# Modulated retention block with group norm and quantised feed-forward projection

A Trainium2 kernel in raw Bass, and a series of changes to it. Each change is traced through the code, then its result is given.

The kernel handles 2048 tokens as 16 tiles of 128, in 8 groups of two tiles. Each engine runs its own instruction stream, and numbered semaphores order every exchange between engines. The second half projects each group into PSUM, and `keep_x2` on Scalar copies it to an `X2` slot. Vector takes the norm statistics (`ln2`, `shift`), Pool takes the inverse root (`ln2_root`), and `normed_x`, `modulate` and `add_shift` produce `Z`, `ZC` and `H2`. Vector then finds a scale per row, Scalar quantises into `U`, PE transposes and multiplies, and `finish` adds the residual held in `XB`; these buffers are small rings whose slots are reused under semaphore counts.

## The inputs

The reference program's inputs, by name, type and shape:

~~~text
L0_attn_x: float32 [1, 2048, 128]
L0_attn_w_qkv: float32 [384, 128]
L0_attn_w_gated: float32 [128, 128]
L0_attn_w_proj: float32 [128, 128]
L0_attn_gn_weight: float32 [128]
L0_attn_gn_bias: float32 [128]
L0_ffn_weight_q: int8 [128, 128]
L0_ffn_weight_scale: float32 [128]
L0_ffn_bias: float32 [128]
L0_c: float32 [1, 128]
L0_wmod: float32 [128, 768]
~~~

## The kernel

This version passes the check below. Parts that the changes do not touch are left out, as marked.

~~~python
from contextlib import ExitStack
import numpy as np
import concourse.bass as bass
from concourse import mybir
F32 = mybir.dt.float32
BF16 = mybir.dt.bfloat16
I32 = mybir.dt.int32
ALU = mybir.AluOpType
ACT = mybir.ActivationFunctionType
AX = mybir.AxisListType
P = 128
T = 2048
C = 128
H, D = 16, 8
L = 32
NJ = P // L
NG = H // NJ
TILES = T // P
GT = 2
GROUPS = TILES // GT
GW = GT * P
NC = GW // L
EARLY = 4
SLOTS = NC + 1
LN_EPS = 1e-5
Q_EPS = 1e-6
Q_MAX = 127.0
ROUND = 12582912.0
WIDTHS = dict(ident=P, ropec=TILES * 2 * D, ropes=TILES * 2 * D, mask=P, qdec=L, vdec=H, jmask=NJ, kmask=L,
# ... lines 30 to 34 left out
CONSTS = _n
def constants():
# ... lines 37 to 39 left out
    t = np.arange(T, dtype=np.float32)
    angle = (t[:, None] * inv_freq[None, :]).astype(np.float32).astype(np.float64)
    scale = ((half + 0.4 * D) / (1.4 * D))[None, :].astype(np.float64) ** ((t - T // 2) / 512.0)[:, None]
    cos, sin = np.cos(angle), np.sin(angle)
    def table(first, second):
        return np.concatenate([first, second], axis=1)
    ropec = np.stack([table(cos * scale, cos * scale), table(cos / scale, cos / scale)], axis=1)
    ropes = np.stack([table(-sin * scale, sin * scale), table(-sin / scale, sin / scale)], axis=1)
    by_tile = lambda a: a.reshape(TILES, P, 2 * D).transpose(1, 0, 2).reshape(P, TILES * 2 * D)
    p = np.arange(P)
    pos = np.arange(L)
    head_of = p // D
    j, s = p // L, p % L
    head = NJ * np.arange(NG)[None, :] + j[:, None]
    mask = (pos[None, None, :] >= s[:, None, None]) * gamma[head][:, :, None] ** (-float(L)) * D ** -0.5
    c = {
        "ident": np.eye(P),
        "ropec": by_tile(ropec),
        "ropes": by_tile(ropes),
        "mask": mask.reshape(P, P),
        "qdec": gamma[head_of][:, None] ** pos[None, :],
        "vdec": gamma[None, :] ** (L - p % L)[:, None],
        "jmask": (head_of % NJ)[:, None] == np.arange(NJ)[None, :],
        "kmask": ((head_of % NJ)[:, None] == (pos // D)[None, :]) * D ** -0.5,
        "decay": np.where(np.arange(SLOTS)[None, :] == 0, 0.0, gamma[head_of][:, None] ** float(L)),
        "heads": (head_of[:, None] == head_of[None, :]) / -float(D),
    }
    return np.concatenate([np.asarray(c[k], np.float32) for k in WIDTHS], axis=1)
def build(nc, x, wqkv, wgate, wproj, gnw, gnb, wq8, wscale, fbias, cvec, wmod, consts, out):
    with ExitStack() as ctx:
        def sb(name, shape, dt=F32):
            return ctx.enter_context(nc.sbuf_tensor(name, shape, dt))
        def sem(name):
            return ctx.enter_context(nc.semaphore(name))
        X = sb("X", [P, TILES, C])
        K = sb("K", [P, CONSTS])
# ... lines 76 to 96 left out
        gscale = sb("gscale", [P, C])
        gbias = sb("gbias", [P, C])
        wf0 = sb("wf0", [C, C])
        wf = sb("wf", [C, C])
# ... lines 101 to 107 left out
        XN = sb("XN", [P, 2, GT, C])
        HT = sb("HT", [C, GROUPS, GW])
        SG = sb("SG", [C, T])
        T1 = sb("T1", [P, 2, 2 * C])
        T2 = sb("T2", [P, 2, 2 * C])
        QK = sb("QK", [P, 2, GT, 2 * C])
        VD = sb("VD", [P, 2, GT, C])
        QG = sb("QG", [C, 2, NG, GW])
        KX = sb("KX", [C, 2, NC, NJ, L])
        VX = sb("VX", [P, 2, NC, NG, L])
        VB = sb("VB", [P, 2, GT, NJ, C])
        AM = sb("AM", [P, 3, NJ * P])
        KV = sb("KV", [C, 2, L, SLOTS])
        SC = sb("SC", [C, 2, L, SLOTS])
        DEC = sb("DEC", [C, L, SLOTS])
        Y = sb("Y", [C, T])
        SGY = sb("SGY", [C, T])
        gst = sb("gst", [C, GROUPS, 6])
        gmv = sb("gmv", [C, 2])
        ghead = sb("ghead", [C, 2])
        nmw = sb("nmw", [C, 1])
        WpW = sb("WpW", [C, C])
        WpB = sb("WpB", [C, C])
        WpN = sb("WpN", [C, C])
        WA = sb("WA", [C, C])
        WB = sb("WB", [C, C])
        gsq = sb("gsq", [C, 1])
        gve = sb("gve", [C, 1])
        grs = sb("grs", [C, 1])
        X2 = sb("X2", [P, 4, GT, C])
        XB = sb("XB", [P, 6, GT, C])
        st2 = sb("st2", [P, TILES, 6])
        mv2 = sb("mv2", [P, TILES, 2])
        ve2 = sb("ve2", [P, TILES])
        rs2 = sb("rs2", [P, TILES])
        nb2 = sb("nb2", [P, TILES])
        Z = sb("Z", [P, 2, GT, C])
        ZC = sb("ZC", [P, 2, GT, C])
        H2 = sb("H2", [P, 3, GT, C])
        am = sb("am", [P, TILES])
        xs = sb("xs", [P, TILES])
        rx = sb("rx", [P, TILES])
        U = sb("U", [P, 2, GT, C])
        rbias = sb("rbias", [P, 2])
        XQ = sb("XQ", [C, 2, GW], BF16)
        OUT = sb("OUT", [P, 4, GT, C])
        def bank(name):
            return ctx.enter_context(nc.psum_tensor(name, [P, 512], F32))
        pH = bank("pH")
        pQ = [bank("pQ0"), bank("pQ1")]
        pR = bank("pR")
        pK = bank("pK")
        pA = [bank("pA0"), bank("pA1")]
        pY = bank("pY")
        pP = [pA[0], pA[1], pY, pH]
        pU = [pR, pK]
        pF = [pQ[0], pQ[1]]
        pT = [pA[0], pA[1]]
        pL = [pY, pH]
        x_loaded = [sem(f"x_loaded{g}") for g in range(GROUPS)]
        consts_loaded = sem("consts_loaded")
        ident_loaded = sem("ident_loaded")
        mod_loaded = sem("mod_loaded")
        mod_rows_loaded = sem("mod_rows_loaded")
        weights_loaded = sem("weights_loaded")
        out_weights_loaded = sem("out_weights_loaded")
        dve_set = sem("dve_set")
        qg_zeroed, vb_zeroed, vx_zeroed = sem("qg_zeroed"), sem("vb_zeroed"), sem("vx_zeroed")
        silu_ready, silu_rows = sem("silu_ready"), sem("silu_rows")
        mod_psum, mcol_ready, mrow_ready = sem("mod_psum"), sem("mcol_ready"), sem("mrow_ready")
        mod_step = sem("mod_step")
        gates_ready = sem("gates_ready")
        ln1_stats, ln1_mv, ln1_ve, ln1_rstd = sem("ln1_stats"), sem("ln1_mv"), sem("ln1_ve"), sem("ln1_rstd")
        xn_ready, ht_psum, ht_ready = sem("xn_ready"), sem("ht_psum"), sem("ht_ready")
        qkv_psum, qkv_read = sem("qkv_psum"), sem("qkv_read")
        g_psum, g_ready = sem("g_psum"), sem("g_ready")
        rope_parts, qk_ready, vd_ready = sem("rope_parts"), sem("qk_ready"), sem("vd_ready")
        qt_psum, kt_psum, kx_ready = sem("qt_psum"), sem("kt_psum"), sem("kx_ready")
        qg_first, qg_ready = sem("qg_first"), sem("qg_ready")
        warm_zeroed = sem("warm_zeroed")
        vb_loaded = [sem("vb_loaded0"), sem("vb_loaded1")]
        vx_ready = sem("vx_ready")
        kv_psum, kv_ready, states_ready = sem("kv_psum"), sem("kv_ready"), sem("states_ready")
        a_psum, a_ready, y_partial = sem("a_psum"), sem("a_ready"), sem("y_partial")
        y_psum, y_ready, gn_stats = sem("y_psum"), sem("y_ready"), sem("gn_stats")
        gn_step, gn_psum, gn_ve, gn_rstd = sem("gn_step"), sem("gn_psum"), sem("gn_ve"), sem("gn_rstd")
        gate_ready, prep_step, gated_y = sem("gate_ready"), sem("prep_step"), sem("gated_y")
        wa_ready, wb_ready = sem("wa_ready"), sem("wb_ready")
        proj_psum, x2_ready = sem("proj_psum"), sem("x2_ready")
        xb_ready = sem("xb_ready")
        ln2_stats, ln2_mv, ln2_ve, ln2_rstd = sem("ln2_stats"), sem("ln2_mv"), sem("ln2_ve"), sem("ln2_rstd")
        nb2_ready = sem("nb2_ready")
        z_ready, zc_ready, h2_ready = sem("z_ready"), sem("zc_ready"), sem("h2_ready")
        amax_ready, xs_ready, rx_ready = sem("amax_ready"), sem("xs_ready"), sem("rx_ready")
        u_ready, u_psum, xq_ready = sem("u_ready"), sem("u_psum"), sem("xq_ready")
# ... lines 203 to 209 left out
        def _(sp):
            def load_x(g):
                sp.dma_start(X[:, GT * g:GT * g + GT, :], x_tiles[:, GT * g:GT * g + GT, :]).then_inc(x_loaded[g], 16)
            load_x(0)
            sp.dma_start(Cc[:], cvec).then_inc(mod_loaded, 16)
            sp.dma_start(Wmod[:, 0:2 * C], wmod[:, 0:2 * C]).then_inc(mod_loaded, 16)
            sp.dma_start(K[:, 0:P], consts[:, 0:P]).then_inc(ident_loaded, 16)
            sp.dma_start(Wqkv[:], wqkv).then_inc(weights_loaded, 16)
            load_x(1)
            sp.dma_start(K[:, P:CONSTS], consts[:, P:CONSTS]).then_inc(consts_loaded, 16)
            sp.dma_start(Wg[:], wgate).then_inc(weights_loaded, 16)
            load_x(2)
            sp.dma_start(Wmod[:, 2 * C:6 * C], wmod[:, 2 * C:6 * C]).then_inc(mod_rows_loaded, 16)
            for g in range(3, GROUPS):
                load_x(g)
            sp.dma_start(Wp[:], wproj).then_inc(out_weights_loaded, 16)
            sp.dma_start(W8[:], wq8).then_inc(out_weights_loaded, 16)
            sp.dma_start(Gn[:, 0:1], gnw).then_inc(out_weights_loaded, 16)
            sp.dma_start(Gn[:, 1:2], gnb).then_inc(out_weights_loaded, 16)
            sp.dma_start(Frow[:, 0, :], wscale.partition_broadcast(P)).then_inc(out_weights_loaded, 16)
            sp.dma_start(Frow[:, 1, :], fbias.partition_broadcast(P)).then_inc(out_weights_loaded, 16)
            def spread_v(g):
                b = g % 2
                sp.wait_ge(vd_ready, GT * (g + 1))
                if g >= 2:
                    sp.wait_ge(kv_psum, g - 1)
                for m in range(NJ):
                    rows = slice(L * m, L * m + L)
                    sp.dma_start(VB[rows, b, :, m, :], VD[rows, b, :, :]).then_inc(vb_loaded[b], 16)
            sp.wait_ge(vb_zeroed, 1)
            for g in range(GROUPS):
                spread_v(g)
            for g in range(GROUPS - 1):
                sp.wait_ge(out_ready, GT * (g + 1))
                sp.dma_start(out_tiles[:, GT * g:GT * g + GT, :], OUT[:, g % 4, :, :]).then_inc(out_stored[g % 4], 16)
            for i in range(GT):
                n = GT * (GROUPS - 1) + i
                sp.wait_ge(out_ready, n + 1)
                sp.dma_start(out_tiles[:, n, :], OUT[:, (GROUPS - 1) % 4, i, :]).then_inc(last_stored, 16)
            for b in range(4):
                sp.wait_ge(out_stored[b], 16 * ((GROUPS - 2 - b) // 4 + 1))
            sp.wait_ge(last_stored, 16 * GT)
        @block.gpsimd
        def _(pool):
# ... lines 254 to 257 left out
            def ln1_root(g):
                t = slice(GT * g, GT * g + GT)
                pool.wait_ge(ln1_mv, GT * (g + 1))
                pool.tensor_scalar(ve1[:, t], mv1[:, t, 1], LN_EPS, None, ALU.add).then_inc(ln1_ve, 1)
                pool.wait_ge(ln1_ve, g + 1)
                pool.tensor_tensor(rs1[:, t], ve1[:, t], expo[:], ALU.pow).then_inc(ln1_rstd, 1)
            def ln2_root(g):
                t = slice(GT * g, GT * g + GT)
                pool.wait_ge(ln2_ve, g + 1)
                pool.tensor_tensor(rs2[:, t], ve2[:, t], expo[:], ALU.pow).then_inc(ln2_rstd, 1)
            def add_rotations(g):
                for i in range(GT):
                    n = GT * g + i
                    pool.wait_ge(rope_parts, 2 * (n + 1))
                    if g >= 2:
                        pool.wait_ge(kv_psum, g - 1)
                    pool.tensor_tensor(QK[:, g % 2, i, :], T1[:, n % 2, :], T2[:, n % 2, :], ALU.add)\
                        .then_inc(qk_ready, 1)
            def gate_y(g):
                pool.wait_ge(y_ready, g + 1)
                pool.wait_ge(g_ready, g + 1)
                t = slice(GW * g, GW * g + GW)
                pool.tensor_tensor(SGY[:, t], Y[:, t], SG[:, t], ALU.mult).then_inc(gated_y, 1)
            def gated_weights():
                pool.wait_ge(gate_ready, 2)
                pool.tensor_tensor(gscale[:], Frow[:, 0, :], gate[:, 1, :], ALU.mult).then_inc(prep_step, 1)
                pool.tensor_tensor(WpG[:], Wp[:], gate[:, 0, :], ALU.mult).then_inc(prep_step, 1)
                pool.tensor_tensor(gbias[:], Frow[:, 1, :], gate[:, 1, :], ALU.mult).then_inc(gates_ready, 1)
                pool.wait_ge(prep_step, 1)
                pool.tensor_tensor(wf[:], wf0[:], gscale[:], ALU.mult).then_inc(prep_step, 1)
            def normed_weights():
                pool.wait_ge(prep_step, 2)
                pool.tensor_scalar(WpW[:], WpG[:], Gn[:, 0:1], None, ALU.mult).then_inc(gates_ready, 1)
                pool.tensor_scalar(WpB[:], WpG[:], Gn[:, 1:2], None, ALU.mult).then_inc(gates_ready, 1)
            def split_weights(k):
                part, rest, after = [(0, wf, wf1), (1, wf1, wf2), (2, wf2, None)][k]
                pool.wait_ge(prep_step, 3 + 2 * k)
                ins = pool.tensor_copy(wpart[:, part, :], rest[:])
                if after is None:
                    ins.then_inc(gates_ready, 1)
                else:
                    ins.then_inc(prep_step, 1)
                    pool.wait_ge(prep_step, 4 + 2 * k)
                    pool.tensor_tensor(after[:], rest[:], wpart[:, part, :], ALU.subtract).then_inc(prep_step, 1)
# ... lines 302 to 309 left out
            for g in range(GROUPS):
                if 1 <= g <= EARLY:
                    gate_y(g - 1)
                if g + 2 < GROUPS:
                    add_rotations(g + 2)
                if g + 4 < GROUPS:
                    ln1_root(g + 4)
                if g == 3:
                    gated_weights()
                if g == 4:
                    normed_weights()
                if g in (5, 6, 7):
                    split_weights(g - 5)
            pool.wait_ge(gn_ve, 1)
            pool.tensor_tensor(grs[:], gve[:], expo[:, 0:1], ALU.pow).then_inc(gn_rstd, 1)
            for g in range(EARLY, GROUPS):
                gate_y(g)
            def add_bias(g):
                if g >= 6:
                    pool.wait_ge(out_ready, GT * (g - 5))
                pool.tensor_tensor(XB[:, g % 6], X2[:, g % 4], gbias[:, None, :].to_broadcast([P, GT, C]),
                                   ALU.add).then_inc(xb_ready, 1)
            def add_shift(g):
                pool.wait_ge(zc_ready, g + 1)
                if g >= 3:
                    pool.wait_ge(u_ready, GT * (g - 2))
                pool.tensor_tensor(H2[:, g % 3], ZC[:, g % 2], mrow[:, 1:2, :].to_broadcast([P, GT, C]), ALU.add)\
                    .then_inc(h2_ready, 1)
            for g in range(GROUPS + 1):
                if 2 <= g:
                    add_shift(g - 2)
                if g < GROUPS:
                    ln2_root(g)
                if g >= 1:
                    add_bias(g - 1)
            add_shift(GROUPS - 1)
        @block.scalar
        def _(act):
            act.wait_ge(mod_loaded, 32)
            act.activation(silu_c[:], Cc[:], ACT.Silu).then_inc(silu_ready, 1)
            def norm_in(g):
                act.wait_ge(mcol_ready, 2)
                act.wait_ge(ht_psum, g + 1)
                act.activation(HT[:, g, :], pH[:, 0:GW], ACT.Identity, bias=mcol[:, 0:1], scale=mcol[:, 1:2])\
                    .then_inc(ht_ready, 1)
            def gate_in(g):
                act.wait_ge(g_psum, g + 1)
                act.activation(SG[:, GW * g:GW * g + GW], pH[:, GW:2 * GW], ACT.Silu).then_inc(g_ready, 1)
            def late_gates_in(k):
                act.wait_ge(g_psum, EARLY + 2 * (k + 1))
                t = GW * (EARLY + 2 * k)
                act.activation(SG[:, t:t + 2 * GW], pQ[k][:], ACT.Silu).then_inc(g_ready, 2)
            def spread_k(g):
                act.wait_ge(consts_loaded, 16)
                act.wait_ge(kt_psum, g + 1)
                if g >= 2:
                    act.wait_ge(a_psum, GT * (g - 1))
                for j in range(NJ):
                    act.activation(KX[:, g % 2, :, j, :], pK[:, 0:GW].rearrange("p (n t) -> p n t", t=L), ACT.Copy,
                                   scale=const["jmask"][:, j:j + 1])\
                        .then_inc(kx_ready, 1)
            def spread_v(g, chunks=range(NJ)):
                b = g % 2
                act.wait_ge(vx_zeroed, 1)
                act.wait_ge(vd_ready, GT * (g + 1))
                if g >= 2:
                    act.wait_ge(y_psum, g - 1)
                src = VD[:, b].rearrange("p i (q c) -> p i q c", q=NG)
                for m in chunks:
                    for j in range(NJ):
                        act.copy(VX[L * j:L * j + L, b, m::NJ, :, D * j:D * j + D],
                                 src[L * m:L * m + L, :, :, D * j:D * j + D]).then_inc(vx_ready, 1)
            def spread_q(g):
                act.wait_ge(qg_zeroed, 1)
                act.wait_ge(qt_psum, g + 1)
                if g >= 2:
                    act.wait_ge(y_psum, g - 1)
                for q in range(NG):
                    rows = slice(L * q, L * q + L)
                    act.copy(QG[rows, g % 2, q, :], pR[rows, 0:GW]).then_inc(qg_ready, 1)
            norm_in(0)
            norm_in(1)
            spread_v(0, range(NJ // 2))
            spread_k(0)
            gate_in(0)
            spread_v(0, range(NJ // 2, NJ))
            gate_in(1)
            spread_q(1)
            norm_in(2)
            spread_k(1)
            spread_v(1)
            gate_in(2)
            norm_in(3)
            for g in range(1, GROUPS):
                if g + 1 < GROUPS:
                    spread_q(g + 1)
                    spread_k(g + 1)
                    spread_v(g + 1)
                if g + 2 < EARLY:
                    gate_in(g + 2)
                if g + 3 < GROUPS:
                    norm_in(g + 3)
            def keep_x2(g):
                act.wait_ge(proj_psum, g + 1)
                if g >= 4:
                    act.wait_ge(xb_ready, g - 3)
                    act.wait_ge(zc_ready, g - 3)
                act.copy(X2[:, g % 4], pP[g % 4][:, 0:GW].rearrange("p (i c) -> p i c", i=GT)).then_inc(x2_ready, 1)
            def normed_x(g):
                act.wait_ge(nb2_ready, g + 1)
                if g >= 2:
                    act.wait_ge(zc_ready, g - 1)
                for i in range(GT):
                    n = GT * g + i
                    act.activation(Z[:, g % 2, i, :], X2[:, g % 4, i, :], ACT.Identity, bias=nb2[:, n:n + 1],
                                   scale=rs2[:, n:n + 1]).then_inc(z_ready, 1)
            def quantize(g):
                b = g % 2
                act.wait_ge(rx_ready, g + 1)
                if g >= 2:
                    act.wait_ge(u_psum, g - 1)
                for i in range(GT):
                    n = GT * g + i
                    act.activation(U[:, b, i, :], H2[:, g % 3, i, :], ACT.Identity, bias=rbias[:, 0:1],
                                   scale=rx[:, n:n + 1]).then_inc(u_ready, 1)
            def unbias_tile(i):
                act.wait_ge(u_psum, GROUPS - 1 + i + 1)
                act.activation(XQ[:, (GROUPS - 1) % 2, P * i:P * i + P], pT[i][:, 0:P], ACT.Identity,
                               bias=rbias[:, 1:2]).then_inc(xq_ready, 1)
            def unbias(g):
                b = g % 2
                act.wait_ge(u_psum, g + 1)
                if g >= 2:
                    act.wait_ge(ffn_psum, g - 1)
                act.activation(XQ[:, b, :], pU[b][:, 0:GW], ACT.Identity, bias=rbias[:, 1:2]).then_inc(xq_ready, 1)
            late_gates_in(0)
            act.wait_ge(gates_ready, 2)
            act.wait_ge(gn_rstd, 1)
            act.activation(WA[:], WpW[:], ACT.Copy, scale=grs[:]).then_inc(wa_ready, 1)
            late_gates_in(1)
            keep_x2(0)
            keep_x2(1)
            for g in range(1, GROUPS):
                if g >= 3:
                    quantize(g - 3)
                normed_x(g - 1)
                if g + 1 < GROUPS:
                    keep_x2(g + 1)
                if g >= 3:
                    unbias(g - 3)
            normed_x(GROUPS - 1)
            quantize(GROUPS - 3)
            quantize(GROUPS - 2)
            unbias(GROUPS - 3)
            quantize(GROUPS - 1)
            unbias(GROUPS - 2)
            for i in range(GT):
                unbias_tile(i)
        @block.vector
        def _(dve):
            def ln1(g):
                dve.wait_ge(x_loaded[g], 16)
                for i in range(GT):
                    n = GT * g + i
                    dve.bn_stats(st1[:, n, :], X[:, n, :]).then_inc(ln1_stats, 1)
                for i in range(GT):
                    n = GT * g + i
                    dve.wait_ge(ln1_stats, n + 1)
                    dve.bn_aggr(mv1[:, n, :], st1[:, n, :]).then_inc(ln1_mv, 1)
            def ln1_apply(g):
                dve.wait_ge(ln1_rstd, g + 1)
                if g >= 2:
                    dve.wait_ge(ht_psum, g - 1)
                for i in range(GT):
                    n = GT * g + i
                    dve.tensor_scalar(XN[:, g % 2, i, :], X[:, n, :], mv1[:, n, 0:1], rs1[:, n:n + 1],
                                      ALU.subtract, ALU.mult).then_inc(xn_ready, 1)
            ropec = const["ropec"].rearrange("p (n a d) -> p n a d", n=TILES, a=2)
            ropes = const["ropes"].rearrange("p (n a r i) -> p n a r i", n=TILES, a=2, r=2)
            def rope(g, i):
# ... lines 490 to 492 left out
                ps = pQ[n % 2]
                dve.wait_ge(qkv_psum, n + 1)
                if n >= 2:
                    dve.wait_ge(qk_ready, n - 1)
                dve.tensor_tensor(T1[:, n % 2, :].rearrange("p (a h d) -> p a h d", a=2, h=H),
                                  ps[:, 0:2 * C].rearrange("p (a h d) -> p a h d", a=2, h=H),
                                  ropec[:, n, :, None, :].to_broadcast([P, 2, H, D]), ALU.mult)\
                    .then_inc(rope_parts, 1)
                for a in range(2):
                    src = ps[:, C * a:C * a + C].rearrange("p (h r i) -> p h r i", h=H, r=2)
                    ins = dve.tensor_tensor(
                        T2[:, n % 2, C * a:C * a + C].rearrange("p (h r i) -> p h r i", h=H, r=2),
                        src[:, :, ::-1, :], ropes[:, n, a, None, :, :].to_broadcast([P, H, 2, D // 2]), ALU.mult)
                ins.then_inc(rope_parts, 1)
            def decay_v(g, i):
                b, n = g % 2, GT * g + i
                ps = pQ[n % 2]
                if i == 0 and g >= 2:
                    dve.wait_ge(vb_loaded[b], 16 * NJ * (g // 2))
                    dve.wait_ge(vx_ready, NJ * NJ * (g - 1))
                dve.tensor_tensor(VD[:, b, i, :].rearrange("p (h d) -> p h d", h=H),
                                  ps[:, 2 * C:3 * C].rearrange("p (h d) -> p h d", h=H),
                                  const["vdec"][:, :, None].to_broadcast([P, H, D]), ALU.mult)\
                    .then_inc(vd_ready, 1)
            def decay_y(g):
                dve.wait_ge(y_psum, g + 1)
                dve.tensor_tensor(Y[:, GW * g:GW * g + GW].rearrange("p (n t) -> p n t", t=L),
                                  pY[:, 0:GW].rearrange("p (n t) -> p n t", t=L),
                                  const["qdec"][:, None, :].to_broadcast([C, NC, L]), ALU.mult).then_inc(y_ready, 1)
            def states(g):
                b = g % 2
# ... lines 524 to 531 left out
                dve.tensor_tensor(KV[:, b, :, 1:SLOTS].rearrange("p e n -> p n e"),
                                  pR[:, GW:2 * GW].rearrange("p (n e) -> p n e", e=L),
                                  const["kmask"][:, None, :].to_broadcast([C, NC, L]), ALU.mult).then_inc(kv_ready, 1)
                dve.wait_ge(kv_ready, 2 * (g + 1))
                dve.tensor_tensor_scan(SC[:, b].rearrange("p e n -> p (e n)"), DEC[:].rearrange("p e n -> p (e n)"),
                                       KV[:, b].rearrange("p e n -> p (e n)"), 0.0, ALU.mult, ALU.add)\
                    .then_inc(states_ready, 1)
            def mask_scores(n):
                dve.wait_ge(a_psum, n + 1)
                if n >= 3:
                    dve.wait_ge(y_partial, n - 2)
                dve.tensor_tensor(AM[:, n % 3, :].rearrange("p (m t) -> p m t", m=NJ),
                                  pA[n % 2][:].rearrange("p (m t) -> p m t", m=NJ),
                                  const["mask"][:, None, :].to_broadcast([P, NJ, P]), ALU.mult).then_inc(a_ready, 1)
            def group_stats(g):
                dve.wait_ge(y_ready, g + 1)
                dve.bn_stats(gst[:, g, :], Y[:, GW * g:GW * g + GW]).then_inc(gn_stats, 1)
            def gates(k):
                raw = mrow[:, ::3, :]
# ... lines 551 to 554 left out
                elif k == 1:
                    dve.tensor_scalar(cb1[:], mrow[:, 2, :], 1.0, None, ALU.add)
                    dve.wait_ge(mod_step, 4)
                    dve.tensor_scalar(gate_big[:], gate_abs[:], 0.25, None, ALU.max).then_inc(mod_step, 1)
                else:
                    dve.wait_ge(mod_step, 5)
# ... lines 561 to 569 left out
            dve.tensor_copy(mcol[:, 0:1], pA[0][:, 0:1]).then_inc(mcol_ready, 1)
            dve.tensor_scalar(mcol[:, 1:2], pA[0][:, 1:2], 1.0, None, ALU.add).then_inc(mcol_ready, 1)
            ln1(1)
            dve.wait_ge(silu_ready, 1)
            dve.memset(silu_b[:], 1.0).then_inc(mod_step, 1)
            dve.wait_ge(mod_step, 1)
            dve.tensor_scalar(silu_b[:], silu_b[:], silu_c[:], None, ALU.mult).then_inc(silu_rows, 1)
            dve.wait_ge(consts_loaded, 16)
            dve.tensor_copy(DEC[:], const["decay"][:, None, :].to_broadcast([C, L, SLOTS])).then_inc(mod_step, 1)
            ln1_apply(1)
            for i in range(GT):
# ... lines 581 to 586 left out
            for q in range(NG):
                rows = slice(L * q, L * q + L)
                dve.tensor_copy(QG[rows, 0, q, :], pR[rows, 0:GW]).then_inc(qg_first, 1)
            for i in range(GT):
                rope(1, i)
# ... lines 592 to 627 left out
            dve.wait_ge(gn_step, 3)
            dve.tensor_scalar(gsq[:], ghead[:, 0:1], ghead[:, 0:1], LN_EPS, ALU.mult, ALU.subtract)\
                .then_inc(gn_step, 1)
            dve.tensor_tensor(nmw[:], ghead[:, 0:1], Gn[:, 0:1], ALU.mult).then_inc(gn_step, 1)
            dve.wait_ge(gn_step, 4)
            dve.scalar_tensor_tensor(gve[:], ghead[:, 1:2], -1.0, gsq[:], ALU.mult, ALU.subtract).then_inc(gn_ve, 1)
            dve.wait_ge(gn_step, 5)
            dve.wait_ge(gates_ready, 3)
            dve.tensor_scalar(WpN[:], WpG[:], nmw[:], None, ALU.mult).then_inc(gn_step, 1)
            dve.wait_ge(gn_step, 6)
            dve.wait_ge(gn_rstd, 1)
            dve.scalar_tensor_tensor(WB[:], WpN[:], grs[:], WpB[:], ALU.mult, ALU.add).then_inc(wb_ready, 1)
            def shift(g):
                t = slice(GT * g, GT * g + GT)
                dve.wait_ge(ln2_rstd, g + 1)
                dve.scalar_tensor_tensor(nb2[:, t], mv2[:, t, 0], -1.0, rs2[:, t], ALU.mult, ALU.mult)\
                    .then_inc(nb2_ready, 1)
            def ln2(g):
                dve.wait_ge(x2_ready, g + 1)
                for i in range(GT):
                    dve.bn_stats(st2[:, GT * g + i, :], X2[:, g % 4, i, :]).then_inc(ln2_stats, 1)
                for i in range(GT):
                    n = GT * g + i
                    dve.wait_ge(ln2_stats, n + 1)
                    dve.bn_aggr(mv2[:, n, :], st2[:, n, :]).then_inc(ln2_mv, 1)
                if g >= 1:
                    shift(g - 1)
                t = slice(GT * g, GT * g + GT)
                dve.wait_ge(ln2_mv, GT * (g + 1))
                dve.tensor_scalar(ve2[:, t], mv2[:, t, 1], LN_EPS, None, ALU.add).then_inc(ln2_ve, 1)
            def modulate(g):
                dve.wait_ge(z_ready, GT * (g + 1))
                if g >= 2:
                    dve.wait_ge(h2_ready, g - 1)
                dve.tensor_tensor(ZC[:, g % 2], Z[:, g % 2], cb1[:, None, :].to_broadcast([P, GT, C]), ALU.mult)\
                    .then_inc(zc_ready, 1)
            def finish(g, i):
                b, n = g % 2, GT * g + i
                dve.wait_ge(ffn_psum, g + 1)
                dve.wait_ge(xb_ready, g + 1)
                if g >= 4:
                    dve.wait_ge(out_stored[g % 4], 16)
                dve.scalar_tensor_tensor(OUT[:, g % 4, i, :], pF[b][:, P * i:P * i + P], xs[:, n:n + 1],
                                         XB[:, g % 6, i, :], ALU.mult, ALU.add).then_inc(out_ready, 1)
            def absmax(g):
                t = slice(GT * g, GT * g + GT)
                dve.wait_ge(h2_ready, g + 1)
                dve.tensor_reduce(am[:, t], H2[:, g % 3], AX.X, ALU.max, apply_absolute_value=True)\
                    .then_inc(amax_ready, 1)
            def scale(g):
                t = slice(GT * g, GT * g + GT)
                dve.wait_ge(amax_ready, g + 1)
                dve.tensor_scalar(xs[:, t], am[:, t], Q_EPS, 1.0 / Q_MAX, ALU.max, ALU.mult).then_inc(xs_ready, 1)
            def inverse(g):
                t = slice(GT * g, GT * g + GT)
                dve.wait_ge(xs_ready, g + 1)
                dve.reciprocal(rx[:, t], xs[:, t]).then_inc(rx_ready, 1)
            for g in range(GROUPS):
                ln2(g)
                if g >= 2:
                    absmax(g - 2)
                    if g >= 4:
                        finish(g - 4, 0)
                    scale(g - 2)
                    if g >= 4:
                        finish(g - 4, 1)
                    inverse(g - 2)
                if g >= 1:
                    modulate(g - 1)
            last = GROUPS - 1
            shift(last)
            absmax(last - 1)
            modulate(last)
            scale(last - 1)
            finish(last - 3, 0)
            inverse(last - 1)
            finish(last - 3, 1)
            absmax(last)
            scale(last)
            inverse(last)
            for g in range(last - 2, last):
                for i in range(GT):
                    finish(g, i)
            for i in range(GT):
                n = GT * last + i
                dve.wait_ge(ffn_psum, last + i + 1)
                dve.wait_ge(xb_ready, GROUPS)
                dve.wait_ge(out_stored[last % 4], 16)
                dve.scalar_tensor_tensor(OUT[:, last % 4, i, :], pL[i][:, 0:P], xs[:, n:n + 1],
                                         XB[:, last % 6, i, :], ALU.mult, ALU.add).then_inc(out_ready, 1)
        @block.tensor
        def _(pe):
            ident = const["ident"]
            def keep_warm(n):
                for _ in range(n):
                    pe.matmul(pA[1][:, 0:P], warm[:], warm[:], start=True, stop=True)
# ... lines 724 to 729 left out
            def transpose_x(g):
                pe.wait_ge(ident_loaded, 16)
                pe.wait_ge(xn_ready, GT * (g + 1))
                if g >= 1:
                    pe.wait_ge(ht_ready, g)
                if g >= 2:
                    pe.wait_ge(g_ready, min(g, EARLY))
                for i in range(GT):
                    ins = pe.transpose(pH[:, P * i:P * i + P], XN[:, g % 2, i, :], ident)
                ins.then_inc(ht_psum, 1)
            def project_qkv(g, i):
                n = GT * g + i
                pe.wait_ge(weights_loaded, 32)
                pe.wait_ge(ht_ready, g + 1)
                if n >= 2:
                    pe.wait_ge(vd_ready, n - 1)
                pe.matmul(pQ[n % 2][:, 0:3 * C], HT[:, g, P * i:P * i + P], Wqkv[:], start=True, stop=True)\
                    .then_inc(qkv_psum, 1)
            def q_spread(g):
                if g == 0:
                    pe.wait_ge(qg_first, NG)
                else:
                    pe.wait_ge(qg_ready, NG * g)
            def project_gate(g):
                pe.wait_ge(ht_ready, max(g + 1, 2))
                if g >= 1:
                    pe.wait_ge(g_ready, g)
                pe.matmul(pH[:, GW:2 * GW], Wg[:], HT[:, g, :], start=True, stop=True).then_inc(g_psum, 1)
            def late_gate(g):
                k, half = (g - EARLY) // 2, (g - EARLY) % 2
                pe.wait_ge(vd_ready, TILES)
                pe.matmul(pQ[k][:, GW * half:GW * half + GW], Wg[:], HT[:, g, :], start=True, stop=True)\
                    .then_inc(g_psum, 1)
            def transpose_qk(g):
# ... lines 764 to 777 left out
            def chunk_states(g):
                b = g % 2
                pe.wait_ge(vb_loaded[b], 16 * NJ * (g // 2 + 1))
                q_spread(max(g, 1))
                if g >= 1:
                    pe.wait_ge(kv_ready, 2 * g)
                for i in range(GT):
                    for q in range(NG):
                        ch = slice(L * q, L * q + L)
                        ins = pe.matmul(pR[ch, GW + P * i:GW + P * i + P], QK[:, b, i, C + L * q:C + L * q + L],
                                        VB[:, b, i, :, ch], start=True, stop=True)
                ins.then_inc(kv_psum, 1)
            def scores(g, i):
                b, n = g % 2, GT * g + i
                if n >= 2:
                    pe.wait_ge(a_ready, n - 1)
                for m in range(NJ):
                    t = slice(P * i + L * m, P * i + L * m + L)
                    ins = pe.matmul(pA[n % 2][:, P * m:P * m + P],
                                    KX[:, b, NJ * i + m, :, :].rearrange("p j s -> p (j s)"), QG[:, b, :, t],
                                    start=True, stop=True)
                ins.then_inc(a_psum, 1)
            def times_v(g, i):
                b, n = g % 2, GT * g + i
                pe.wait_ge(a_ready, n + 1)
                for m in range(NJ):
                    k = NJ * i + m
                    for q in range(NG):
                        ins = pe.matmul(pY[L * q:L * q + L, L * k:L * k + L], VX[:, b, k, q, :],
                                        AM[:, n % 3, P * m + L * q:P * m + L * q + L],
                                        start=(k == 0), stop=False, skip_group_check=True)
                ins.then_inc(y_partial, 1)
            def times_states(g, i):
                b = g % 2
                pe.wait_ge(states_ready, g + 1)
                for k in range(NJ * i, NJ * i + NJ):
                    for q in range(NG):
                        ins = pe.matmul(pY[L * q:L * q + L, L * k:L * k + L], SC[:, b, :, k],
                                        QG[:, b, q, L * k:L * k + L], start=False, stop=True, skip_group_check=True)
                if i == GT - 1:
                    ins.then_inc(y_psum, 1)
# ... lines 819 to 865 left out
            def residual(g):
                b = g % 4
                if g == 2:
                    pe.wait_ge(y_ready, GROUPS)
                if g == 3:
                    pe.wait_ge(ht_ready, GROUPS)
                if g >= 4:
                    pe.wait_ge(x2_ready, g - 3)
                pe.matmul(pP[b][:, 0:GW], ident, X[:, GT * g:GT * g + GT, :].rearrange("p i c -> p (i c)"),
                          start=True, stop=False, skip_group_check=True)
            def project_out(g):
                b = g % 4
                pe.wait_ge(gated_y, g + 1)
                for i in range(GT):
                    t = slice(GW * g + P * i, GW * g + P * i + P)
                    dst = pP[b][:, P * i:P * i + P]
                    pe.matmul(dst, SG[:, t], WB[:], start=False, stop=False, skip_group_check=True)
                    ins = pe.matmul(dst, SGY[:, t], WA[:], start=False, stop=True, skip_group_check=True)
                ins.then_inc(proj_psum, 1)
            def transpose_u(g):
                b = g % 2
                pe.wait_ge(u_ready, GT * (g + 1))
                if g >= 2:
                    pe.wait_ge(xq_ready, g - 1)
                for i in range(GT):
                    ins = pe.transpose(pU[b][:, P * i:P * i + P], U[:, b, i, :], ident)
                ins.then_inc(u_psum, 1)
            def feed_forward(g):
                b = g % 2
                pe.wait_ge(xq_ready, g + 1)
                if g >= 2:
                    pe.wait_ge(out_ready, GT * (g - 1))
                for i in range(GT):
                    for w in range(3):
                        ins = pe.matmul(pF[b][:, P * i:P * i + P], XQ[:, b, P * i:P * i + P], wpart[:, w, :],
                                        start=(w == 0), stop=(w == 2))
                ins.then_inc(ffn_psum, 1)
# ... lines 903 to 928 left out
            def transpose_tile(i):
                pe.wait_ge(u_ready, GT * (GROUPS - 1) + i + 1)
                pe.wait_ge(x2_ready, GROUPS)
                pe.transpose(pT[i][:, 0:P], U[:, (GROUPS - 1) % 2, i, :], ident).then_inc(u_psum, 1)
            def feed_forward_tile(i):
                pe.wait_ge(xq_ready, GROUPS - 1 + i + 1)
                for w in range(3):
                    ins = pe.matmul(pL[i][:, 0:P], XQ[:, (GROUPS - 1) % 2, P * i:P * i + P], wpart[:, w, :],
                                    start=(w == 0), stop=(w == 2))
                ins.then_inc(ffn_psum, 1)
# ... lines 939 to 943 left out
def kernel(**inputs):
# ... lines 945 to 965 left out
    args = [nc.dram_tensor(k, v.shape, mybir.dt.from_np(v.dtype), kind="ExternalInput").ap() for k, v in arrays.items()]
    out = nc.dram_tensor("out", (T, C), F32, kind="ExternalOutput").ap()
# ... lines 968 to 971 left out
~~~

## The check

Each version is built for the chip and then run in the instruction-level simulator with its race detector on. The run must end, and the outputs must be finite and agree with the reference within bounds. A version can fail by a data race (a PSUM bank conflict among them), a semaphore race, a deadlock, NaN or inf, wrong values, a read of memory that it has not written, or a refusal by the build. The simulator fills memory that was never written with NaN and refuses most reads of bytes that still belong to an earlier tile.

## Change 1, to the kernel above

This one passes the check and is taken as given; later changes start from it.

~~~diff
--- before.py
+++ after.py
@@ -134,7 +134,7 @@
         gsq = sb("gsq", [C, 1])
         gve = sb("gve", [C, 1])
         grs = sb("grs", [C, 1])
-        X2 = sb("X2", [P, 4, GT, C])
+        X2 = sb("X2", [P, 6, GT, C])
         XB = sb("XB", [P, 6, GT, C])
         st2 = sb("st2", [P, TILES, 6])
         mv2 = sb("mv2", [P, TILES, 2])
@@ -171,7 +171,6 @@
         mod_rows_loaded = sem("mod_rows_loaded")
         weights_loaded = sem("weights_loaded")
         out_weights_loaded = sem("out_weights_loaded")
-        dve_set = sem("dve_set")
         qg_zeroed, vb_zeroed, vx_zeroed = sem("qg_zeroed"), sem("vb_zeroed"), sem("vx_zeroed")
         silu_ready, silu_rows = sem("silu_ready"), sem("silu_rows")
         mod_psum, mcol_ready, mrow_ready = sem("mod_psum"), sem("mcol_ready"), sem("mrow_ready")
@@ -179,7 +178,7 @@
         gates_ready = sem("gates_ready")
         ln1_stats, ln1_mv, ln1_ve, ln1_rstd = sem("ln1_stats"), sem("ln1_mv"), sem("ln1_ve"), sem("ln1_rstd")
         xn_ready, ht_psum, ht_ready = sem("xn_ready"), sem("ht_psum"), sem("ht_ready")
-        qkv_psum, qkv_read = sem("qkv_psum"), sem("qkv_read")
+        qkv_psum = sem("qkv_psum")
         g_psum, g_ready = sem("g_psum"), sem("g_ready")
         rope_parts, qk_ready, vd_ready = sem("rope_parts"), sem("qk_ready"), sem("vd_ready")
         qt_psum, kt_psum, kx_ready = sem("qt_psum"), sem("kt_psum"), sem("kx_ready")
@@ -327,7 +326,7 @@
             def add_bias(g):
                 if g >= 6:
                     pool.wait_ge(out_ready, GT * (g - 5))
-                pool.tensor_tensor(XB[:, g % 6], X2[:, g % 4], gbias[:, None, :].to_broadcast([P, GT, C]),
+                pool.tensor_tensor(XB[:, g % 6], X2[:, g % 6], gbias[:, None, :].to_broadcast([P, GT, C]),
                                    ALU.add).then_inc(xb_ready, 1)
             def add_shift(g):
                 pool.wait_ge(zc_ready, g + 1)
@@ -335,14 +334,17 @@
                     pool.wait_ge(u_ready, GT * (g - 2))
                 pool.tensor_tensor(H2[:, g % 3], ZC[:, g % 2], mrow[:, 1:2, :].to_broadcast([P, GT, C]), ALU.add)\
                     .then_inc(h2_ready, 1)
-            for g in range(GROUPS + 1):
-                if 2 <= g:
+            ln2_root(0)
+            ln2_root(1)
+            for g in range(1, GROUPS + 1):
+                if g >= 2:
                     add_shift(g - 2)
-                if g < GROUPS:
-                    ln2_root(g)
-                if g >= 1:
-                    add_bias(g - 1)
+                if g >= 2:
+                    add_bias(g - 2)
+                if g + 1 < GROUPS:
+                    ln2_root(g + 1)
             add_shift(GROUPS - 1)
+            add_bias(GROUPS - 1)
         @block.scalar
         def _(act):
             act.wait_ge(mod_loaded, 32)
@@ -411,17 +413,17 @@
                     norm_in(g + 3)
             def keep_x2(g):
                 act.wait_ge(proj_psum, g + 1)
-                if g >= 4:
-                    act.wait_ge(xb_ready, g - 3)
-                    act.wait_ge(zc_ready, g - 3)
-                act.copy(X2[:, g % 4], pP[g % 4][:, 0:GW].rearrange("p (i c) -> p i c", i=GT)).then_inc(x2_ready, 1)
+                if g >= 6:
+                    act.wait_ge(xb_ready, g - 5)
+                    act.wait_ge(zc_ready, g - 5)
+                act.copy(X2[:, g % 6], pP[g % 4][:, 0:GW].rearrange("p (i c) -> p i c", i=GT)).then_inc(x2_ready, 1)
             def normed_x(g):
                 act.wait_ge(nb2_ready, g + 1)
                 if g >= 2:
                     act.wait_ge(zc_ready, g - 1)
                 for i in range(GT):
                     n = GT * g + i
-                    act.activation(Z[:, g % 2, i, :], X2[:, g % 4, i, :], ACT.Identity, bias=nb2[:, n:n + 1],
+                    act.activation(Z[:, g % 2, i, :], X2[:, g % 6, i, :], ACT.Identity, bias=nb2[:, n:n + 1],
                                    scale=rs2[:, n:n + 1]).then_inc(z_ready, 1)
             def quantize(g):
                 b = g % 2
@@ -447,14 +449,14 @@
             act.wait_ge(gn_rstd, 1)
             act.activation(WA[:], WpW[:], ACT.Copy, scale=grs[:]).then_inc(wa_ready, 1)
             late_gates_in(1)
-            keep_x2(0)
-            keep_x2(1)
+            for g in range(3):
+                keep_x2(g)
             for g in range(1, GROUPS):
                 if g >= 3:
                     quantize(g - 3)
                 normed_x(g - 1)
-                if g + 1 < GROUPS:
-                    keep_x2(g + 1)
+                if g + 2 < GROUPS:
+                    keep_x2(g + 2)
                 if g >= 3:
                     unbias(g - 3)
             normed_x(GROUPS - 1)
@@ -645,13 +647,12 @@
             def ln2(g):
                 dve.wait_ge(x2_ready, g + 1)
                 for i in range(GT):
-                    dve.bn_stats(st2[:, GT * g + i, :], X2[:, g % 4, i, :]).then_inc(ln2_stats, 1)
+                    dve.bn_stats(st2[:, GT * g + i, :], X2[:, g % 6, i, :]).then_inc(ln2_stats, 1)
                 for i in range(GT):
                     n = GT * g + i
                     dve.wait_ge(ln2_stats, n + 1)
                     dve.bn_aggr(mv2[:, n, :], st2[:, n, :]).then_inc(ln2_mv, 1)
-                if g >= 1:
-                    shift(g - 1)
+            def variance(g):
                 t = slice(GT * g, GT * g + GT)
                 dve.wait_ge(ln2_mv, GT * (g + 1))
                 dve.tensor_scalar(ve2[:, t], mv2[:, t, 1], LN_EPS, None, ALU.add).then_inc(ln2_ve, 1)
@@ -682,18 +683,26 @@
                 t = slice(GT * g, GT * g + GT)
                 dve.wait_ge(xs_ready, g + 1)
                 dve.reciprocal(rx[:, t], xs[:, t]).then_inc(rx_ready, 1)
-            for g in range(GROUPS):
+            for g in range(2):
                 ln2(g)
+                variance(g)
+            for g in range(1, GROUPS):
+                if g < GROUPS - 1:
+                    shift(g - 1)
+                    ln2(g + 1)
+                    variance(g + 1)
+                if g == GROUPS - 2:
+                    shift(g)
                 if g >= 2:
                     absmax(g - 2)
+                if g >= 2:
                     if g >= 4:
                         finish(g - 4, 0)
                     scale(g - 2)
                     if g >= 4:
                         finish(g - 4, 1)
                     inverse(g - 2)
-                if g >= 1:
-                    modulate(g - 1)
+                modulate(g - 1)
             last = GROUPS - 1
             shift(last)
             absmax(last - 1)
~~~

## Change 2, on top of change 1

~~~diff
--- before.py
+++ after.py
@@ -339,10 +339,12 @@
             for g in range(1, GROUPS + 1):
                 if g >= 2:
                     add_shift(g - 2)
-                if g >= 2:
+                if 2 <= g < GROUPS - 2:
                     add_bias(g - 2)
                 if g + 1 < GROUPS:
                     ln2_root(g + 1)
+                if g >= GROUPS - 2:
+                    add_bias(g - 2)
             add_shift(GROUPS - 1)
             add_bias(GROUPS - 1)
         @block.scalar
@@ -452,9 +454,11 @@
             for g in range(3):
                 keep_x2(g)
             for g in range(1, GROUPS):
-                if g >= 3:
+                if 3 <= g < GROUPS - 1:
                     quantize(g - 3)
                 normed_x(g - 1)
+                if g == GROUPS - 1:
+                    quantize(g - 3)
                 if g + 2 < GROUPS:
                     keep_x2(g + 2)
                 if g >= 3:
~~~

The change moves add_bias behind ln2_root in the last Pool iterations and moves quantize(GROUPS - 4) behind normed_x(GROUPS - 2) on the Scalar engine. Two things are to be checked: whether normed_x(GROUPS - 2) can get its nb2_ready and zc_ready counts without that quantize, and whether xb_ready still reaches the counts that finish and keep_x2 await.

`normed_x(6)` awaits `nb2_ready` at 7 and `zc_ready` at 5. The first comes from `shift(6)` in Vector trip 6, which needs `ln2_root(6)` in Pool trip 5, behind `add_shift(3)`; that awaits `modulate(3)` and `u_ready` at 2, from `quantize(0)`. The second comes from `modulate(4)` in Vector trip 5, which awaits `normed_x(4)` and `add_shift(2)`. `quantize(4)` supplies counts 9 and 10 of `u_ready`, and none of these steps asks for more than 2. `normed_x(6)` can run first.

The guard `2 <= g < GROUPS - 2` runs `add_bias(0)` to `add_bias(3)`, the guard `g >= GROUPS - 2` runs `add_bias(4)` to `add_bias(6)`, and one call after the loop runs `add_bias(7)`: eight increments in group order. `keep_x2(6)` and `keep_x2(7)` await 1 and 2, given in Pool trips 2 and 3. `add_bias(4)` now stands behind `ln2_root(7)`, which needs `variance(7)` in Vector trip 6. Up to there Vector has called `finish` for groups 0 and 1, with counts 1 and 2. `finish(4, 0)`, which awaits 5, comes after the Vector loop, so `xb_ready` reaches every awaited count.

Verdict: it passes the check.

Result: the version passed the check.

## Change 3, on top of change 1

~~~diff
--- before.py
+++ after.py
@@ -455,8 +455,8 @@
                 if g >= 3:
                     quantize(g - 3)
                 normed_x(g - 1)
-                if g + 2 < GROUPS:
-                    keep_x2(g + 2)
+                if g + 1 < GROUPS:
+                    keep_x2(g + 1)
                 if g >= 3:
                     unbias(g - 3)
             normed_x(GROUPS - 1)
@@ -647,7 +647,7 @@
             def ln2(g):
                 dve.wait_ge(x2_ready, g + 1)
                 for i in range(GT):
-                    dve.bn_stats(st2[:, GT * g + i, :], X2[:, g % 6, i, :]).then_inc(ln2_stats, 1)
+                    dve.bn_stats(st2[:, GT * g + i, :], X2[:, g % 4, i, :]).then_inc(ln2_stats, 1)
                 for i in range(GT):
                     n = GT * g + i
                     dve.wait_ge(ln2_stats, n + 1)
~~~

The change makes the Scalar loop call keep_x2(g + 1) in place of keep_x2(g + 2) and makes bn_stats in ln2 read X2 at g % 4. Two things are to be checked: whether x2_ready rises once per group, in group order, given the three keep_x2 calls before the loop, and whether ln2(g) reads the X2 slot that keep_x2(g) writes.

The line `for g in range(3):` calls `keep_x2(0)` to `keep_x2(2)`, which brings `x2_ready` to 3. Trip 1 of the Scalar loop then calls `keep_x2(g + 1)` with g = 1, so group 2 is copied a second time into slot 2 and `x2_ready` reaches 4 while slot 3 is unwritten. This second copy follows `normed_x(0)`, which awaits `nb2_ready` at 1, from `shift(0)`. Its own wait, `proj_psum` at 3, was met by the first copy, and `if g >= 6:` skips the other two. On Vector, `ln2(2)` comes right after `shift(0)`, and its wait of 3 on `x2_ready` was also met by the first copy. Scalar has waited for Vector only through `shift(0)`, so no wait puts the second write to slot 2 after the `bn_stats` read of it. That is a data race on `X2`.

`g % 4` and `g % 6` agree for groups 0 to 3, so `ln2(2)` does read slot 2. From group 4 they differ: `ln2(4)` reads slot 0 while `keep_x2(4)` fills slot 4. That wrong read falls in Vector trip 3, two trips after the race.

Verdict: it fails with a data race.

Result: the version failed with a data race.

~~~text
RaceCondition: Single-core race (core 0)
WRITE(X2) without proper synchronization with prior op READ(X2) which is DVE instruction #206, but this WRITE is only synchronized with DVE instructions through #205.
Prior Instruction I-1129 : DVE BNStats wait:S[x2_ready]>=3 out=[dt.float32@st2_set+24:[[96, 128], [1, 6]]] in=[dt.float32@X2_set+512:[[1536, 128], [1, 128]]]  update:S[ln2_stats]++1
Current Instruction I-626 : ACT TensorCopy wait:S[proj_psum]>=3 out=[dt.float32@X2_set+512:[[1536, 128], [1, 256]]] in=[dt.float32@pY_set:[[512, 128], [1, 256]]]  update:S[x2_ready]++1
~~~

## Change 4, on top of change 1

~~~diff
--- before.py
+++ after.py
@@ -452,9 +452,11 @@
             for g in range(3):
                 keep_x2(g)
             for g in range(1, GROUPS):
-                if g >= 3:
+                if 3 <= g < GROUPS - 1:
                     quantize(g - 3)
                 normed_x(g - 1)
+                if g == GROUPS - 1:
+                    quantize(g - 3)
                 if g + 2 < GROUPS:
                     keep_x2(g + 2)
                 if g >= 3:
~~~

The change moves quantize(GROUPS - 4) from before normed_x(GROUPS - 2) to after it in the last Scalar iteration, and touches no other engine. Two things are to be checked: whether normed_x(GROUPS - 2) can get its nb2_ready and zc_ready counts before that quantize signals u_ready, and whether that quantize still precedes unbias(GROUPS - 4), which awaits the u_psum count it leads to.

`normed_x(6)` awaits `nb2_ready` at 7 and `zc_ready` at 5. `shift(6)` gives the first in Vector trip 6, directly after `variance(7)`. It needs `ln2_root(6)`, which Pool issues in trip 5 behind `add_shift(3)`, and that awaits `u_ready` at 2, from `quantize(0)`. `modulate(4)` gives the second in Vector trip 5; it awaits `normed_x(4)` and `add_shift(2)`, and group 2 is below the `if g >= 3:` guard on `u_ready`. `quantize(4)` contributes increments 9 and 10 of `u_ready`, which none of these steps awaits. The moved call holds nothing back.

The guard `3 <= g < GROUPS - 1` runs `quantize(0)` to `quantize(3)`, and `g == GROUPS - 1` runs `quantize(4)`, so each group is still quantised once, in order. In trip 7 the Scalar order is `normed_x(6)`, `quantize(4)`, `unbias(4)`, since `g + 2 < GROUPS` is false. `unbias(4)` awaits `u_psum` at 5, from `transpose_u(4)`, which awaits `u_ready` at 10. Both increments come from the call issued just before it. `quantize(4)` itself awaits `inverse(4)`, in Vector trip 6, and the chain closes forward.

Verdict: it passes the check.

Result: the version passed the check.
